# A change to a kernel

A Trainium2 kernel in raw Bass. Each change is traced through the code before it is run; then its result is given, and at the end why.

## The inputs

From the reference program:

~~~python
kernel_name = 'mk_adaln_d1_jaxref_r4_50fd78'
~~~

The reference program's inputs, by name, type and shape:

~~~text
L0_attn_x: float32 [8, 1024, 256]
L0_attn_W_q: float32 [256, 256]
L0_attn_W_k: float32 [256, 256]
L0_attn_W_v: float32 [256, 256]
L0_attn_W_o: float32 [256, 256]
L0_attn_W_down_kv: float32 [256, 64]
L0_attn_W_up_k: float32 [64, 256]
L0_attn_W_up_v: float32 [64, 256]
L0_ffn_w_gate: float32 [704, 256]
L0_ffn_w_up: float32 [704, 256]
L0_ffn_w_down: float32 [256, 704]
L0_c: float32 [8, 256]
L0_wmod: float32 [256, 1536]
~~~

## The kernel

This version passes the check below. Parts that the changes do not touch are left out, as marked.

~~~python
from contextlib import ExitStack
import concourse.bass as bass
from concourse import mybir
F32 = mybir.dt.float32
BF16 = mybir.dt.bfloat16
U32 = mybir.dt.uint32
ALU = mybir.AluOpType
ACT = mybir.ActivationFunctionType
AX = mybir.AxisListType
P = 128
B, S, D = 8, 1024, 256
H, HD, DL = 16, 16, 64
# ... lines 13 to 17 left out
HALF = 512
UH = 4
UNITS = H // UH
TERMS = 6
KROWS = TERMS * HD
# ... lines 23 to 25 left out
VW = 32
# ... lines 27 to 38 left out
def setup_stage(nc, ctx, t, keep):
    st = ctx.enter_context(ExitStack())
    def sb(name, shape, dt):
        return st.enter_context(nc.sbuf_tensor(name, shape, dt))
    def sem(name):
        return st.enter_context(nc.semaphore(name))
# ... lines 45 to 53 left out
    down_ps = st.enter_context(nc.psum_tensor("down_ps", [P, HALF], F32))
    weights_in, c_in = sem("weights_in"), sem("c_in")
    silu_done, wkv_sum, wq_scaled = sem("silu_done"), sem("wkv_sum"), sem("wq_scaled")
    mod_done, turned, turned_copied, down_done, setup_done = (
        sem("mod_done"), sem("turned"), sem("turned_copied"), sem("down_done"), sem("setup_done"))
    block = st.enter_context(nc.Block())
    @block.sync
    def _(sp):
        with nc.allow_non_contiguous_dma("2048 elements, once"):
            for k in range(DC):
                sp.dma_start(c_cols[:, k, :], t["c"][:, k * P:(k + 1) * P].rearrange("b p -> p b")).then_inc(c_in, 16)
        sp.dma_start(wk[:], t["wk"].rearrange("(k p) n -> p k n", p=P)).then_inc(weights_in, 16)
        sp.dma_start(wv[:], t["wv"].rearrange("(k p) n -> p k n", p=P)).then_inc(weights_in, 16)
        sp.dma_start(wd[:], t["w_down_kv"].rearrange("(k p) n -> p k n", p=P)).then_inc(weights_in, 16)
        sp.dma_start(keep["wq"][:], t["wq"].rearrange("(k p) n -> p k n", p=P)).then_inc(weights_in, 16)
        sp.dma_start(keep["wup_k"][:], t["w_up_k"]).then_inc(weights_in, 16)
# ... lines 70 to 75 stand in the diff
        nc.scalar.activation(keep["silu_c"][:], c_cols[:], ACT.Silu).then_inc(silu_done, 1)
    @block.tensor
    def _(pe):
        pe.wait_ge(weights_in, 16 * 8)
        pe.wait_ge(silu_done, 1)
        for j in range(2 * DC):
            for k in range(DC):
                mm = pe.matmul(mod_ps[:, j * B:(j + 1) * B], wmod_lo[:, k, j * P:(j + 1) * P],
                               keep["silu_c"][:, k, :], start=(k == 0), stop=(k == DC - 1))
        mm.then_inc(mod_done, 1)
        pe.wait_ge(wkv_sum, 1)
        for r in range(DC):
            for k in range(DC):
                mm = pe.transpose(turn_ps[:, (k * DC + r) * P:(k * DC + r + 1) * P],
                                  wkv[:, r, k * P:(k + 1) * P], keep["ident"][:])
        mm.then_inc(turned, 1)
# ... lines 92 to 95 left out
                               start=(k == 0), stop=(k == DC - 1))
        mm.then_inc(down_done, 1)
    @block.vector
    def _(dve):
        dve.wait_ge(weights_in, 16 * 8)
        nc.vector.tensor_tensor(wkv[:], wk[:], wv[:], ALU.add).then_inc(wkv_sum, 1)
        dve.wait_ge(mod_done, 1)
        n = DC * B
        nc.vector.tensor_copy(keep["mod_cols"][:, 0:n], mod_ps[:, 0:n]).then_inc(setup_done, 1)
        nc.vector.tensor_scalar(keep["mod_cols"][:, n:2 * n], mod_ps[:, n:2 * n], 1.0, None,
                                ALU.add).then_inc(setup_done, 1)
        dve.wait_ge(turned, 1)
        nc.vector.tensor_copy(wkv_t[:].rearrange("p k n -> p (k n)"), turn_ps[:]).then_inc(turned_copied, 1)
        dve.wait_ge(down_done, 1)
        nc.vector.tensor_copy(keep["wkvd"][:].rearrange("p k n -> p (k n)"),
                              down_ps[:, 0:DC * DL]).then_inc(setup_done, 1)
# ... lines 112 to 117 stand in the diff
    BLOCKS = 8
    RING = 8
    POOL_RESTS = ()
    def sb(name, shape, dt):
# ... lines 122 to 128 stand in the diff
    var_eps = sb("var_eps", [P, TH], F32)
    minus_half = sb("minus_half", [P, TH], F32)
    rstd = sb("rstd", [P, TH], F32)
    minus_mean = sb("minus_mean", [P, TH], F32)
    offset = sb("offset", [P, TH], F32)
    h_t = [sb(f"h_t{i}", [P, DC, HALF], F32) for i in range(2)]
    lat_t = [sb(f"lat_t{i}", [DL, HALF], F32) for i in range(2)]
    rows = sb("rows", [P, 2, S], F32)
    full = sb("full", [P, RING, HALF], F32)
    rest = sb("rest", [P, RING, HALF], F32)
    parts = sb("parts", [P, RING, 3, HALF], BF16)
    v_out = [sb(f"v_out{i}", [P, TH, H, VW], F32) for i in range(2)]
    xt_ps = st.enter_context(nc.psum_tensor("xt_ps", [P, DC, HALF], F32))
    q_ps = st.enter_context(nc.psum_tensor("q_ps", [P, DC, HALF], F32))
    lat_ps = st.enter_context(nc.psum_tensor("lat_ps", [P, HALF], F32))
# ... lines 144 to 150 stand in the diff
        sem("xt_ready"), sem("h_ready"), sem("q_ready"), sem("lat_ready"), sem("lat_copied"),
        sem("k_ready"), sem("v_ready"), sem("v_copied"))
    full_ready, high_ready, rest_ready, middle_ready, low_ready = (
        sem("full_ready"), sem("high_ready"), sem("rest_ready"), sem("middle_ready"), sem("low_ready"))
    lat_free, q_free, k_free = sem("lat_free"), sem("q_free"), sem("k_free")
    inverse_ready, pool_rest_ready = sem("inverse_ready"), sem("pool_rest_ready")
    parts_free = [sem(f"parts_free{i}") for i in range(RING)]
    v_free = [sem(f"v_free{i}") for i in range(2)]
    block = st.enter_context(nc.Block())
    def later(b, hf, n):
        h = hf + n
        return None if isinstance(b, int) and 2 * b + h >= 2 * B else (b + h // 2, h % 2)
    @block.sync
    def _(sp):
        sp.dma_start(rows[:], t["decay_rows"]).then_inc(rows_loaded, 16)
        def load_x(b, hf):
# ... lines 167 to 194 stand in the diff
        for i in range(RING):
            sp.wait_ge(parts_free[i], 16 * (1 + BLOCKS // RING * 2))
        sp.dma_start(keep["toeplitz"][:], t["toeplitz"]).then_inc(toeplitz_loaded, 16)
        load_stack(sp, t, keep["first_low"][0], Q_TERMS, 0, 0, Q_LOW, keep["first_low_loaded"])
        load_stack(sp, t, keep["first_low"][1], K_TERMS, 0, 0, K_LOW, keep["first_low_loaded"])
        steps(B - 1)
        sp.wait_ge(toeplitz_loaded, 16)
        for i in range(RING):
            sp.wait_ge(parts_free[i], 16 * (1 + BLOCKS // RING * 2 * B))
        for i in range(2):
            sp.wait_ge(v_free[i], 16 * UNITS * (1 + B))
    @block.vector
# ... lines 207 to 220 stand in the diff
            for i in range(TH):
                nc.vector.bn_aggr(mean_var[:, i, :], stats[:, i, :]).then_inc(aggr_done, 1)
            dve.wait_ge(aggr_done, TH * (h + 1))
            nc.vector.tensor_scalar(var_eps[:], mean_var[:, :, 1], EPS, None, ALU.add).then_inc(var_ready, 1)
            nc.vector.tensor_scalar(minus_mean[:], mean_var[:, :, 0], -1.0, None, ALU.mult).then_inc(var_ready, 1)
        def splits(b, hf):
            h = 2 * b + hf
            def scaled(n):
                tensor, chunk, version = n // 4, n // 2 % 2, n % 2
                source = (q_ps, k_ps)[tensor]
                if n in POOL_RESTS and h > 0:
                    dve.wait_ge(pool_rest_ready, len(POOL_RESTS) * (h - 1) + POOL_RESTS.index(n) + 1)
                dve.wait_ge((q_ready, k_ready)[tensor], DC * h + chunk + 1)
                op = nc.vector.tensor_tensor(full[:, n % RING, :], source[:, chunk, :],
                                             rows[:, version ^ tensor, hf * HALF:(hf + 1) * HALF], ALU.mult)
                op.then_inc(full_ready, 1)
                if n % 4 == 3:
                    dve.wait_ge(full_ready, BLOCKS * h + n + 1)
                    dve.sem_inc((q_free, k_free)[tensor], 1)
            def without_high(n):
                dve.wait_ge(high_ready, BLOCKS * h + n + 1)
                nc.vector.tensor_tensor(rest[:, n % RING, :], full[:, n % RING, :], parts[:, n % RING, 0, :],
                                        ALU.subtract).then_inc(rest_ready, 1)
            for n in range(BLOCKS + 1):
                if n < BLOCKS:
                    scaled(n)
                if n > 0 and n - 1 not in POOL_RESTS:
                    without_high(n - 1)
                if n == BLOCKS // 2 and later(b, hf, 2):
                    statistics(*later(b, hf, 2))
        def steps(b):
            for hf in range(2):
# ... lines 253 to 270 stand in the diff
                pool.wait_ge(xhat_ready, TH * h)
            nc.gpsimd.tensor_tensor(rstd[:], var_eps[:], minus_half[:], ALU.pow).then_inc(inverse_ready, 1)
            pool.wait_ge(inverse_ready, h + 1)
            nc.gpsimd.tensor_tensor(offset[:], minus_mean[:], rstd[:], ALU.mult).then_inc(rstd_ready, 1)
        def low_parts(b, hf):
            for n in range(BLOCKS):
                nb = BLOCKS * (2 * b + hf) + n
                if n in POOL_RESTS:
                    pool.wait_ge(high_ready, nb + 1)
                    nc.gpsimd.tensor_tensor(rest[:, n % RING, :], full[:, n % RING, :], parts[:, n % RING, 0, :],
                                            ALU.subtract).then_inc(pool_rest_ready, 1)
                pool.wait_ge(middle_ready, nb + 1)
                nc.gpsimd.tensor_tensor(parts[:, n % RING, 2, :], rest[:, n % RING, :], parts[:, n % RING, 1, :],
                                        ALU.subtract).then_inc(low_ready, 1)
                if n == BLOCKS // 2 - 1 and later(b, hf, 2):
# ... lines 286 to 291 stand in the diff
        low_parts(B - 1, 0)
        low_parts(B - 1, 1)
    @block.tensor
    def _(pe):
        def turn(b, hf):
            h = 2 * b + hf
            pe.wait_ge(xhat_ready, TH * (h + 1))
            for i in range(TH):
                for k in range(DC):
                    mm = pe.transpose(xt_ps[:, k, i * P:(i + 1) * P], xhat[hf][:, i, k * P:(k + 1) * P],
                                      keep["ident"][:])
            mm.then_inc(xt_ready, 1)
        def project_q(b, hf):
            h = 2 * b + hf
            pe.wait_ge(h_ready, DC * (h + 1))
            pe.wait_ge(q_free, h + 1)
            for m in range(DC):
                for k in range(DC):
                    mm = pe.matmul(q_ps[:, m, :], keep["wq_s"][:, k, m * P:(m + 1) * P], h_t[hf][:, k, :],
                                   start=(k == 0), stop=(k == DC - 1))
                mm.then_inc(q_ready, 1)
        def latent(b, hf):
            pe.wait_ge(lat_free, 2 * b + hf + 1)
            for k in range(DC):
                mm = pe.matmul(lat_ps[0:DL, :], keep["wkvd"][:, k, :], h_t[hf][:, k, :],
                               start=(k == 0), stop=(k == DC - 1))
            mm.then_inc(lat_ready, 1)
        def project_kv(b, hf):
# ... lines 320 to 322 left out
            for m in range(DC):
                pe.matmul(k_ps[:, m, :], keep["wup_k"][:, m * P:(m + 1) * P], lat_t[hf][:],
                          start=True, stop=True).then_inc(k_ready, 1)
            for i in range(TH):
                at = (v_ps, lat_ps)[i // 2][:, i % 2 * D:(i % 2 + 1) * D]
                mm = pe.matmul(at, lat_t[hf][:, i * P:(i + 1) * P], keep["wup_v"][:], start=True, stop=True)
                if i % 2 == 1:
                    mm.then_inc(v_ready, 1)
        def steps(b):
            for hf in range(2):
                project_q(b, hf)
                latent(b, hf)
                if later(b, hf, 1):
                    turn(*later(b, hf, 1))
                project_kv(b, hf)
        turn(0, 0)
        for b in range(0, B - 1):
            steps(b)
        steps(B - 1)
    @block.scalar
    def _(act):
        for i in range(RING):
            act.sem_inc(parts_free[i], 16)
# ... lines 346 to 352 stand in the diff
            count = held(act, h + 1)
# ... lines 354 to 360 stand in the diff
                                     scale=keep["mod_cols"][:, bass.ds(n_mod + at, 1)]).then_inc(h_ready, 1)
        def normalise(b, hf):
            h = 2 * b + hf
            act.wait_ge(rstd_ready, h + 1)
            for i in range(TH):
                nc.scalar.activation(xhat[hf][:, i, :], x_in[hf][:, i, :], ACT.Identity, bias=offset[:, i:i + 1],
                                     scale=rstd[:, i:i + 1]).then_inc(xhat_ready, 1)
        def copy_latent(b, hf):
            h = 2 * b + hf
            act.wait_ge(lat_ready, h + 1)
# ... lines 371 to 376 stand in the diff
                nc.scalar.activation(
                    v_out[hf][:, 2 * i:2 * i + 2, :, 0:HD],
                    bank[:].rearrange("p (t h c) -> p t h c", t=2, h=H), ACT.Copy).then_inc(v_copied, 1)
            act.wait_ge(v_copied, 2 * (h + 1))
            act.sem_inc(lat_free, 1)
        def high(b, hf, n):
            h = 2 * b + hf
            act.wait_ge(full_ready, BLOCKS * h + n + 1)
            act.wait_ge(parts_free[n % RING], 16 * (BLOCKS // RING * h + n // RING + 1))
            nc.scalar.activation(parts[:, n % RING, 0, :], full[:, n % RING, :], ACT.Copy).then_inc(high_ready, 1)
        def middle(b, hf, n):
            h = 2 * b + hf
            if n in POOL_RESTS:
                act.wait_ge(pool_rest_ready, len(POOL_RESTS) * h + POOL_RESTS.index(n) + 1)
            else:
                others = [i for i in range(BLOCKS) if i not in POOL_RESTS]
                act.wait_ge(rest_ready, len(others) * h + others.index(n) + 1)
            nc.scalar.activation(parts[:, n % RING, 1, :], rest[:, n % RING, :], ACT.Copy).then_inc(middle_ready, 1)
        def steps(b):
            for hf in range(2):
                for n in range(BLOCKS + 1):
                    if n == 6 and later(b, hf, 2):
                        normalise(*later(b, hf, 2))
# ... lines 400 to 405 left out
                    if n == 3 and later(b, hf, 1):
                        modulate(*later(b, hf, 1))
                    if n == 4:
                        copy_v(b, hf)
        normalise(0, 0)
        modulate(0, 0)
        normalise(0, 1)
        for b in range(0, B - 1):
            steps(b)
        steps(B - 1)
    st.close()
def load_stack(sp, t, dst, terms, b, u, version, loaded):
    for n, part in enumerate(terms):
        sp.dma_start(dst[n * HD:(n + 1) * HD],
                     t["splits"][b, version, part, u * UH * HD:(u + 1) * UH * HD, :].rearrange(
                         "(h d) s -> d h s", d=HD)).then_inc(loaded, 16)
def attend_stage(nc, ctx, t, w):
    st = ctx.enter_context(ExitStack())
# ... lines 424 to 430 stand in the diff
    PROBS = 4
    DIAG_EXP = 1
    RING = 3
    LATE = UNITS * B - 2
    OUTS = 4
    OUT_STORES = UH + 1
    def sb(name, shape, dt):
        return st.enter_context(nc.sbuf_tensor(name, shape, dt))
    def sem(name):
        return st.enter_context(nc.semaphore(name))
    low = [[first[0:ROWS]] + [sb(f"{n}_low{i}", [ROWS, UH, S], BF16) for i in range(1, UNITS)]
           for n, first in zip("qk", w["first_low"])]
    up = [[sb(f"{n}_up{i}", [ROWS, UH, S], BF16) for i in range(2)] for n in "qk"]
    v = [sb(f"v{i}", [P, TILES, UH, VW], F32) for i in range(2)]
    probs = sb("probs", [P, PROBS, UH, HALF], F32)
    diag = sb("diag", [P, 2, UH, P], F32)
    shift = sb("shift", [P, 2, UH, HALF], F32)
# ... lines 448 to 450 left out
    row_max = sb("row_max", [P, 2, UH * TILES], F32)
    max_rest = sb("max_rest", [P, UH * TILES], F32)
    max_parts = sb("max_parts", [P, 3, UH * TILES], BF16)
    max_turned = sb("max_turned", [3 * UH * TILES, P], BF16)
    max_whole = sb("max_whole", [UH * TILES, P], F32)
    ident_bf = sb("ident_bf", [P, P], BF16)
# ... lines 457 to 465 left out
    const_loaded, minus_ones_set, ident_ready = sem("const_loaded"), sem("minus_ones_set"), sem("ident_ready")
# ... lines 467 to 478 left out
    maxima_done = sem("maxima_done")
    block = st.enter_context(nc.Block())
    def ring_order_table():
        return {tile: i for i, tile in enumerate(ring_order())}
    def bank_was_free(eng, done, unit, per_unit, i):
        if not (isinstance(unit, int) and per_unit * unit + i < 2):
            eng.wait_ge(done, per_unit * unit + i - 1)
    def ring_order():
        yield "turn", 0
        yield "diagonal", 0, 0
        for unit in range(UNITS * B):
            for g in range(STEPS):
                for h in range(UH):
                    yield "score", unit, g, h
                    if h == 1 and g < STEPS - 1 and is_diagonal(g + 1):
# ... lines 494 to 500 stand in the diff
    def diagonals_before(unit, g):
        return 2 * DIAG * unit + sum(is_diagonal(j) for j in range(g))
    def steps_back(b, u, g, n):
        return (b, u, g - n) if g >= n else (b if u > 0 else b - 1, (u - 1) % UNITS, g - n + STEPS)
# ... lines 505 to 511 stand in the diff
        return (b, u + later, first) if u + later < UNITS else (b + 1, (u + later) % UNITS, first)
    ring_at = ring_order_table()
    @block.sync
    def _(sp):
        sp.dma_start(diag_decay[:], t["diag_decay"]).then_inc(const_loaded, 16)
        def load_low(b, u):
            load_stack(sp, t, low[0][u], Q_TERMS, b, u, Q_LOW, low_loaded[u])
            load_stack(sp, t, low[1][u], K_TERMS, b, u, K_LOW, low_loaded[u])
        def load_up(b, u):
            load_stack(sp, t, up[0][u % 2], Q_TERMS, b, u, Q_UP, up_loaded[u % 2])
            load_stack(sp, t, up[1][u % 2], K_TERMS, b, u, K_UP, up_loaded[u % 2])
        def load_v(b, u):
            sp.dma_start(v[u % 2][:].rearrange("p k h c -> p k (h c)"), t["v"][b, u]).then_inc(v_loaded[u % 2], 16)
        def load_max_rows(unit, u):
            sp.wait_ge(max_turn_copied, 2 * (unit + 1))
            n = UH * TILES
# ... lines 528 to 534 left out
        def load_shift(unit, hf):
# ... lines 536 to 538 left out
            sp.dma_start(shift[:, hf], t["max_whole"].rearrange("(h c) q -> h (c q)", c=TILES)[
                :, hf * HALF:(hf + 1) * HALF].unsqueeze(0).broadcast_to([P, UH, HALF])).then_inc(shift_loaded[hf], 16)
        def store_out(unit, hf):
# ... lines 542 to 544 left out
            for h in range(UH):
                sp.dma_start(t["attn_t"][b, u * UH + h, :, queries],
                             out_t[h * VW:h * VW + HD, n % OUTS, :]).then_inc(out_stored[n % OUTS], 16)
            sp.dma_start(t["sums"][b, u * UH:(u + 1) * UH, queries],
                         out_t[HD:P:VW, n % OUTS, :]).then_inc(out_stored[n % OUTS], 16)
        def step(unit):
# ... lines 551 to 554 left out
            if nonlast:
                load_up((unit + 1) // UNITS, (unit + 1) % UNITS)
                if unit > 0:
                    sp.wait_ge(pv_done, STEPS * unit)
# ... lines 559 to 584 left out
        for unit in range(UNITS * B):
# ... lines 586 to 590 left out
    def _(pool):
# ... lines 592 to 597 left out
        def decay_diagonal(unit, g):
# ... lines 599 to 602 left out
            nc.gpsimd.tensor_tensor(diag[:, g % 2], diag[:, g % 2], diag_decay[:].unsqueeze(1).broadcast_to([P, UH, P]),
# ... lines 604 to 609 left out
                pool.wait_ge(late_decayed, n - 2 * DIAG * LATE + 1)
            if n > 0:
                pool.wait_ge(diag_shifted, n)
            pool.wait_ge(shift_loaded[hf], 16 * (unit + 1))
            nc.gpsimd.tensor_tensor(diag[:, g % 2], diag[:, g % 2], shift[:, hf, :, at:at + P],
                                    ALU.subtract).then_inc(diag_shifted, 1)
        def unit_steps(unit):
            for g in range(DIAG):
                if unit < LATE:
                    decay_diagonal(unit, g)
                shift_diagonal(unit, g)
            for g in range(TILES + DIAG, STEPS):
                if unit < LATE:
                    decay_diagonal(unit, g)
                shift_diagonal(unit, g)
        for unit in range(UNITS * B):
# ... lines 626 to 632 stand in the diff
                pe.wait_ge(ring_drained, at - RING + 1)
            return at % RING
        def max_tile(b, u, i, half):
            unit = UNITS * b + u
            if half == 0:
                if i == 0:
                    pe.wait_ge(low_loaded[u], 16 * 2 * TERMS * (b + 1))
                bank_was_free(pe, maxima_done, unit, MAX_TILES, i)
            h, qb = i // TILES, i % TILES
            mm = pe.matmul(max_ps[:, i % 2, half * HALF:(half + 1) * HALF], low[0][u][0:KROWS, h, qb * P:(qb + 1) * P],
                           low[1][u][0:KROWS, h, half * HALF:(half + 1) * HALF], start=True, stop=True)
            if half == 1:
                mm.then_inc(max_scores_ready, 1)
        def turn_maxima(unit):
            pe.wait_ge(max_parts_ready, 3 * (unit + 1))
            bank = score_ps[:, ring_free("turn", unit), :]
            pe.transpose(bank[0:3 * UH * TILES, 0:P // 2].bitcast(BF16),
                         max_parts[:].rearrange("p t n -> p (t n)"), ident_bf[:])
            pe.transpose(bank[0:UH * TILES, P:2 * P], row_max[:, unit % 2], w["ident"][:]).then_inc(ring_ready, 1)
# ... lines 652 to 670 left out
        def diagonals(b, u, g):
# ... lines 672 to 674 left out
            for h in range(UH):
# ... lines 676 to 678 left out
        def values(b, u, g):
# ... lines 680 to 686 left out
                pe.wait_ge(diag_exp_done, diagonals_before(unit, g + 1))
            pe.wait_ge(ring_drained, ring_at["score", unit, g, UH - 1] + 1)
            for h in range(UH):
                mm = pe.matmul(pv_ps[h * VW:(h + 1) * VW, :], v[u % 2][:, kb, h, :], probs[:, g % PROBS, h, :],
                               start=(kb == 0), stop=(kb == TILES - 1))
            mm.then_inc(pv_done, 1)
        def unit_steps(b, u, first, last):
            unit = UNITS * b + u
            for g in range(STEPS):
                ahead = tiles_of(b, u, g, last)
                for h, halves in enumerate(((0,), (1, 2), (3,), ())):
                    scores(b, u, g, h)
                    if ahead:
                        for j in halves:
                            max_tile(ahead[0], ahead[1], ahead[2] + j // 2, j % 2)
                    if h == 1 and is_diagonal((g + 1) % STEPS) and not (last and g == STEPS - 1):
# ... lines 703 to 709 stand in the diff
                for half in range(2):
# ... lines 711 to 716 stand in the diff
        for u in range(UNITS):
            unit_steps(0, u, u == 0, False)
        for b in range(1, B - 1):
            for u in range(UNITS):
                unit_steps(b, u, False, False)
        for u in range(UNITS):
            unit_steps(B - 1, u, False, u == UNITS - 1)
        for g in range(STEPS - LAG, STEPS):
            values(B - 1, UNITS - 1, g)
    @block.scalar
    def _(act):
        def copy_out(unit, hf):
            n = 2 * unit + hf
            act.wait_ge(pv_done, TILES * (n + 1))
            if n >= OUTS:
                act.wait_ge(out_stored[n % OUTS], 16 * OUT_STORES * (n // OUTS))
# ... lines 733 to 750 left out
        def copy_turned(unit):
# ... lines 752 to 757 left out
            nc.scalar.activation(max_turned[:], bank[0:3 * UH * TILES, 0:P // 2].bitcast(BF16),
                                 ACT.Copy).then_inc(max_turn_copied, 1)
            nc.scalar.activation(max_whole[:], bank[0:UH * TILES, P:2 * P], ACT.Copy).then_inc(max_turn_copied, 1)
            act.wait_ge(max_turn_copied, 2 * (unit + 1))
            act.sem_inc(ring_drained, 1)
        def diagonal_exp(b, u, g):
            unit, at = UNITS * b + u, g % DIAG * P
            act.wait_ge(ring_drained, ring_at["score", unit, g, UH - 1] + 1)
            act.wait_ge(diag_shifted, diagonals_before(unit, g + 1))
            nc.scalar.activation(probs[:, g % PROBS, :, at:at + P], diag[:, g % 2], ACT.Exp).then_inc(diag_exp_done, 1)
        def unit_steps(b, u, first):
            unit = UNITS * b + u
            last = unit == UNITS * B - 1
            for g in range(STEPS):
                if not (first and g < PROBS):
                    act.wait_ge(pv_done, STEPS * unit + g - PROBS + 1)
                for h in range(UH):
                    exp(unit, g, h)
                    if h == 0 and g == 2 and not first:
                        copy_out(unit - 1, 1)
                    if h == 0 and g == TILES + 2:
                        copy_out(unit, 0)
                    if h == DIAG_EXP and not (first and g == 0) and is_diagonal((g - 1) % STEPS):
# ... lines 781 to 787 stand in the diff
        for u in range(UNITS):
            unit_steps(0, u, u == 0)
        for b in range(1, B):
            for u in range(UNITS):
                unit_steps(b, u, False)
        diagonal_exp(B - 1, UNITS - 1, STEPS - 1)
# ... lines 794 to 800 stand in the diff
            count = held(dve, MAX_TILES * (UNITS * b + u) + i + 1)
            dve.wait_ge(const_loaded, 16)
            dve.wait_ge(max_scores_ready, count)
            nc.vector.tensor_tensor_reduce(unread[:, i % 2, :], max_ps[:, i % 2, :], toeplitz[:, at:at + S],
                                           1.0, -3.0e38, ALU.mult, ALU.max,
                                           row_max[:, u % 2, i:i + 1]).then_inc(maxima_done, 1)
        def split_maxima(b, u, part):
            unit, whole = UNITS * b + u, row_max[:, u % 2]
            if part == 0:
                dve.wait_ge(maxima_done, MAX_TILES * (unit + 1))
                nc.vector.tensor_copy(max_parts[:, 0, :], whole).then_inc(max_parts_ready, 1)
            elif part == 1:
                dve.wait_ge(max_parts_ready, 3 * unit + 1)
                nc.vector.tensor_tensor(max_rest[:], whole, max_parts[:, 0, :],
                                        ALU.subtract).then_inc(max_rest_ready, 1)
                nc.vector.tensor_tensor(max_parts[:, 1, :], whole, max_parts[:, 0, :],
                                        ALU.subtract).then_inc(max_parts_ready, 1)
            else:
                dve.wait_ge(max_rest_ready, unit + 1)
                dve.wait_ge(max_parts_ready, 3 * unit + 2)
                nc.vector.tensor_tensor(max_parts[:, 2, :], max_rest[:], max_parts[:, 1, :],
                                        ALU.subtract).then_inc(max_parts_ready, 1)
        def decay_diagonal(b, u, g):
            dve.wait_ge(ring_drained, ring_at["diagonal", UNITS * b + u, g] + 1)
            nc.vector.tensor_tensor(diag[:, g % 2], diag[:, g % 2], diag_decay[:].unsqueeze(1).broadcast_to([P, UH, P]),
# ... lines 826 to 833 stand in the diff
                if n == 0:
                    dve.wait_ge(weights_loaded, 16 * 5)
                    dve.wait_ge(ring_drained, ring_at["score", UNITS * (B - 1) + 1, 0, 0])
                else:
                    dve.wait_ge(weight_step, n)
                quantise_step(nc, n % QUANT_STEPS, weights[n // QUANT_STEPS], weight_buf,
                              weight_scale).then_inc(weight_step, 1)
        def unit_steps(b, u, last):
            unit = UNITS * b + u
            following = (b, u + 1) if u < UNITS - 1 else (b + 1, 0)
            for g in range(STEPS):
                ahead = tiles_of(b, u, g, last)
                for i in range(PER_STEP):
                    if ahead:
                        maxima(ahead[0], ahead[1], ahead[2] + i)
                    if not last and (g, i) in SPLIT_AT:
                        split_maxima(*following, SPLIT_AT.index((g, i)))
                if is_diagonal((g + 1) % STEPS) and LATE <= unit + (g == STEPS - 1) < UNITS * B:
                    decay_diagonal(*steps_on(b, u, g))
                if not ahead:
# ... lines 854 to 859 stand in the diff
            maxima(0, 1, i)
        for u in range(UNITS):
            unit_steps(0, u, False)
        for b in range(1, B - 1):
            for u in range(UNITS):
                unit_steps(b, u, False)
        for u in range(UNITS):
            unit_steps(B - 1, u, u == UNITS - 1)
        dve.wait_ge(weight_step, QUANT_STEPS * len(weights))
        dve.wait_ge(wmod_loaded, 16 * 4)
    st.close()
def in_blocks(v):
    return v.rearrange("p (n c) -> p n c", c=FP4_BLOCK)
def by_block(v):
    return v.unsqueeze(2).broadcast_to([P, v.shape[-1], FP4_BLOCK])
def quantise_step(nc, step, x, buf, scale_part):
# ... lines 876 to 912 left out
def load_inverse(sp, t, w, b, i):
    heads = H // DC
    for k in range(DC):
        sp.dma_start(w["inverse_in"][i % 4][:, k, :], t["inverse"][
            b, k * heads:(k + 1) * heads, i * P:(i + 1) * P].unsqueeze(1).broadcast_to([heads, HD, P])
# ... lines 918 to 920 left out
def feed_setup_stage(nc, ctx, t, w):
    st = ctx.enter_context(ExitStack())
    def sb(name, shape, dt):
        return st.enter_context(nc.sbuf_tensor(name, shape, dt))
    def sem(name):
        return st.enter_context(nc.semaphore(name))
# ... lines 927 to 963 left out
    def _(pool):
        nc.gpsimd.tensor_copy(select[:], w["ident"][0:B, 0:B].unsqueeze(2).broadcast_to([B, B, P])
# ... lines 966 to 968 left out
    def _(pe):
# ... lines 970 to 976 left out
        for i in range(IC):
# ... lines 978 to 980 left out
            for k in range(DC):
                mm = pe.transpose(turn_ps[0:r, n % 2, k * P:(k + 1) * P], wdn[:, k, i * P:i * P + r], w["ident"][:])
            mm.then_inc(w_turned, 1)
            n += 1
        for k, j0 in GU_GROUPS:
            pe.wait_ge(w_copied, n - 1)
            for j in range(j0, min(j0 + 4, GC)):
                mm = pe.transpose(turn_ps[:, n % 2, (j - j0) * P:(j - j0 + 1) * P], wgu[:, j, k * P:(k + 1) * P],
                                  w["ident"][:])
# ... lines 990 to 1040 left out
def feed_stage(nc, ctx, t, w):
# ... lines 1042 to 1053 left out
    def sb(name, shape, dt):
        return st.enter_context(nc.sbuf_tensor(name, shape, dt))
    def sem(name):
        return st.enter_context(nc.semaphore(name))
# ... lines 1058 to 1097 left out
    rows_loaded, gated = sem("mod_rows_loaded"), sem("feed_gated")
# ... lines 1099 to 1115 left out
    def _(sp):
# ... lines 1117 to 1124 left out
        def load_rows(b):
# ... lines 1126 to 1128 left out
            sp.dma_start(w["rows"][:, b % 2], t["mod"][b].unsqueeze(0).broadcast_to([P, 4, D])).then_inc(rows_loaded, 16)
# ... lines 1130 to 1136 left out
    def _(pe):
# ... lines 1138 to 1159 left out
        def turn_hidden(b, i):
            pe.wait_ge(hid_done, TILES * b + i + 1)
            pe.wait_ge(hid_copied, 2 * (TILES * b + i))
            for c in range(IC):
                rows = P if c < IC - 1 else LAST_I
                mm = pe.transpose(hid_ps[0:rows, c * P:(c + 1) * P], hid[i % 2][:, c * P:c * P + rows], w["ident"][:])
            mm.then_inc(hid_turned, 1)
        def turn_input(b, i):
# ... lines 1168 to 1170 left out
            for k in range(DC):
                mm = pe.transpose(turn_ps[:, k * P:(k + 1) * P], h2[i % 4][:, k * P:(k + 1) * P],
                                  w["ident"][:])
# ... lines 1174 to 1269 left out
    def _(pool):
# ... lines 1271 to 1290 left out
        def modulate(b, i):
# ... lines 1292 to 1297 left out
            if b > 0 and i == 0:
                pool.wait_ge(rows_loaded, 16 * b)
# ... lines 1300 to 1329 left out
    def _(dve):
# ... lines 1331 to 1394 left out
        def gate_output(b):
            dve.wait_ge(rows_loaded, 16 * b)
# ... lines 1397 to 1401 left out
        def gate_down(b, part):
            n = IC // 2
            chunks = slice(part * n, (part + 1) * n)
            dve.wait_ge(rows_loaded, 16 * b)
# ... lines 1406 to 1439 left out
def block_kernel(nc, x, wq, wk, wv, wo, w_down_kv, w_up_k, w_up_v, w_gate, w_up, w_down, c, wmod,
                 ident, decay_rows, toeplitz, diag_decay, out, stages="spaf"):
    t = {"x": x, "wq": wq, "wk": wk, "wv": wv, "wo": wo, "w_down_kv": w_down_kv, "w_up_k": w_up_k,
         "w_up_v": w_up_v, "w_gate": w_gate, "w_up": w_up, "w_down": w_down, "c": c, "wmod": wmod,
         "ident": ident, "decay_rows": decay_rows, "toeplitz": toeplitz,
         "diag_decay": diag_decay, "out": out}
    t["splits"] = nc.dram_tensor("splits", (B, 4, 3, D, S), BF16, kind="Internal").ap()
    t["v"] = nc.dram_tensor("v_padded", (B, UNITS, P, TILES, UH * VW), F32, kind="Internal").ap()
    t["attn_t"] = nc.dram_tensor("attn_t", (B, H, HD, S), F32, kind="Internal").ap()
    t["sums"] = nc.dram_tensor("sums_dram", (B, H, S), F32, kind="Internal").ap()
    t["mod"] = nc.dram_tensor("mod_rows", (B, 4, D), F32, kind="Internal").ap()
    t["inverse"] = nc.dram_tensor("inverse_dram", (B, H, S), F32, kind="Internal").ap()
    t["max_whole"] = nc.dram_tensor("max_whole_dram", (UH * TILES, P), F32, kind="Internal").ap()
    with ExitStack() as ctx:
        def sb(stack, name, shape, dt=F32):
            return stack.enter_context(nc.sbuf_tensor(name, shape, dt))
        w = {"ident": sb(ctx, "ident_sb", [P, P]), "silu_c": sb(ctx, "silu_c", [P, DC, B]),
             "wgu": sb(ctx, "wgu", [P, GC, D]), "wdn": sb(ctx, "wdn", [P, DC, FF]),
             "wmod_hi": sb(ctx, "wmod_hi", [P, DC, 4, D])}
        with ExitStack() as middle:
            w["first_low"] = [sb(middle, n + "_low0", [P, UH, S], BF16) for n in "qk"]
            w["first_low_loaded"] = middle.enter_context(nc.semaphore("low_loaded0"))
            w["toeplitz"] = sb(middle, "toeplitz_sb", [P, TOEPLITZ])
            with ExitStack() as front:
                keep = dict(w)
# ... lines 1465 to 1470 stand in the diff
                    project_stage(nc, ctx, t, keep)
            if "a" in stages:
                attend_stage(nc, ctx, t, w)
        if "f" in stages:
            w["rows"] = sb(ctx, "rows_sb", [P, 2, 4, D])
            w["wo"], w["wd_t"] = sb(ctx, "wo", [P, DC, D]), sb(ctx, "wd_t", [P, IC, D])
            w["wo_g"] = sb(ctx, "wo_g", [P, 2, DC, D])
            w["wd_g"] = sb(ctx, "wd_g", [P, 2, IC, D])
            w["attn_in"] = [sb(ctx, f"attn_in{i}", [P, DC, P]) for i in range(4)]
            w["inverse_in"] = [sb(ctx, f"inverse_in{i}", [P, DC, P]) for i in range(4)]
            w["res_in"] = [sb(ctx, f"res_in{i}", [P, D]) for i in range(4)]
            w["tile_loaded"] = [ctx.enter_context(nc.semaphore(f"tile_loaded{i}")) for i in range(4)]
            w["wgu_t"] = sb(ctx, "wgu_t", [P, DC, GU])
            feed_setup_stage(nc, ctx, t, w)
            feed_stage(nc, ctx, t, w)
_INS = ["L0_attn_x", "L0_attn_W_q", "L0_attn_W_k", "L0_attn_W_v", "L0_attn_W_o", "L0_attn_W_down_kv",
        "L0_attn_W_up_k", "L0_attn_W_up_v", "L0_ffn_w_gate", "L0_ffn_w_up", "L0_ffn_w_down", "L0_c", "L0_wmod"]
def constants():
# ... lines 1489 to 1494 left out
    return {
        "ident": np.eye(P, dtype=np.float32),
# ... lines 1497 to 1515 left out
~~~

## The check

Each version is built for the chip and then run in the instruction-level simulator with its race detector on. The run must end, and the outputs must be finite and agree with the reference within bounds. A version can fail by a data race, a semaphore race, a deadlock, NaN or inf, wrong values, a read of memory that it has not written, or a refusal by the build. The simulator fills memory that was never written with NaN and refuses most reads of bytes that still belong to an earlier tile.

## Change 1, to the kernel above

~~~diff
--- before.py
+++ after.py
@@ -70,6 +70,8 @@
         sp.dma_start(keep["wup_v"][:], t["w_up_v"]).then_inc(weights_in, 16)
         sp.dma_start(keep["ident"][:], t["ident"]).then_inc(weights_in, 16)
         sp.dma_start(wmod_lo[:], t["wmod"][:, 0:2 * D].rearrange("(k p) n -> p k n", p=P)).then_inc(weights_in, 16)
+        for hf in range(2):
+            load_tokens(sp, t, keep, 0, hf)
     @block.scalar
     def _(act):
         act.wait_ge(c_in, 16 * DC)
@@ -112,6 +114,9 @@
         nc.vector.tensor_scalar(keep["wq_s"][:], keep["wq"][:], float(D) ** -0.5, None, ALU.mult).then_inc(setup_done, 1)
         dve.wait_ge(setup_done, 4)
     st.close()
+def load_tokens(sp, t, keep, b, hf):
+    sp.dma_start(keep["x_in"][hf][:], t["x"][b, hf * HALF:(hf + 1) * HALF, :].rearrange(
+        "(t p) d -> p t d", p=P)).then_inc(keep["x_loaded"][hf], 16)
 def project_stage(nc, ctx, t, keep):
     st = ctx.enter_context(ExitStack())
     TH = HALF // P
@@ -122,7 +127,7 @@
         return st.enter_context(nc.sbuf_tensor(name, shape, dt))
     def sem(name):
         return st.enter_context(nc.semaphore(name))
-    x_in = [sb(f"x_in{i}", [P, TH, D], F32) for i in range(2)]
+    x_in, x_loaded = keep["x_in"], keep["x_loaded"]
     xhat = [sb(f"xhat{i}", [P, TH, D], F32) for i in range(2)]
     stats = sb("stats", [P, TH, 6], F32)
     mean_var = sb("mean_var", [P, TH, 2], F32)
@@ -144,7 +149,6 @@
     v_ps = st.enter_context(nc.psum_tensor("v_ps", [P, HALF], F32))
     k_ps = st.enter_context(nc.psum_tensor("k_ps", [P, DC, HALF], F32))
     rows_loaded, v_preset, toeplitz_loaded = sem("rows_loaded"), sem("v_preset"), sem("toeplitz_loaded")
-    x_loaded = [sem(f"x_loaded{i}") for i in range(2)]
     stats_done, aggr_done, var_ready, rstd_ready, xhat_ready = (
         sem("stats_done"), sem("aggr_done"), sem("var_ready"), sem("rstd_ready"), sem("xhat_ready"))
     xt_ready, h_ready, q_ready, lat_ready, lat_copied, k_ready, v_ready, v_copied = (
@@ -167,28 +171,28 @@
             h = 2 * b + hf
             if h >= 2:
                 sp.wait_ge(xhat_ready, TH * (h - 1))
-            sp.dma_start(x_in[hf][:], t["x"][b, hf * HALF:(hf + 1) * HALF, :].rearrange(
-                "(t p) d -> p t d", p=P)).then_inc(x_loaded[hf], 16)
+            load_tokens(sp, t, keep, b, hf)
+        def store_v(b, hf):
+            sp.wait_ge(v_copied, 2 * (2 * b + hf) + 2)
+            for u in range(UNITS):
+                sp.dma_start(t["v"][b, u, :, hf * TH:(hf + 1) * TH, :],
+                             v_out[hf][:, :, u * UH:(u + 1) * UH, :].rearrange("p t h c -> p t (h c)")
+                             ).then_inc(v_free[hf], 16)
         def store(b, hf):
             for n in range(BLOCKS):
                 nb = BLOCKS * (2 * b + hf) + n
                 tensor, chunk, version = n // 4, n // 2 % 2, n % 2
                 if n == 2 and later(b, hf, 3):
                     load_x(*later(b, hf, 3))
+                if n == 6:
+                    store_v(b, hf)
                 sp.wait_ge(low_ready, nb + 1)
                 sp.dma_start(t["splits"][b, 2 * tensor + version, :, chunk * P:(chunk + 1) * P,
                                          hf * HALF:(hf + 1) * HALF].rearrange("t p c -> p t c"),
                              parts[:, n % RING]).then_inc(parts_free[n % RING], 16)
-            sp.wait_ge(v_copied, 2 * (2 * b + hf) + 2)
-            for u in range(UNITS):
-                sp.dma_start(t["v"][b, u, :, hf * TH:(hf + 1) * TH, :],
-                             v_out[hf][:, :, u * UH:(u + 1) * UH, :].rearrange("p t h c -> p t (h c)")
-                             ).then_inc(v_free[hf], 16)
         def steps(b):
             for hf in range(2):
                 store(b, hf)
-        load_x(0, 0)
-        load_x(0, 1)
         load_x(1, 0)
         for b in range(0, B - 1):
             steps(b)
@@ -207,14 +211,12 @@
     def _(dve):
         dve.sem_inc(q_free, 1)
         dve.sem_inc(k_free, 1)
-        dve.wait_ge(rows_loaded, 16)
         def statistics(b, hf):
             h = 2 * b + hf
             dve.wait_ge(x_loaded[hf], 16 * b + 16)
             for i in range(TH):
                 nc.vector.bn_stats(stats[:, i, :], x_in[hf][:, i, :]).then_inc(stats_done, 1)
             count = held(dve, TH * (h + 1))
-            dve.wait_ge(rows_loaded, 16)
             dve.wait_ge(stats_done, count)
             if h > 0:
                 dve.wait_ge(rstd_ready, h)
@@ -253,18 +255,14 @@
                 splits(b, hf)
         statistics(0, 0)
         statistics(0, 1)
+        dve.wait_ge(rows_loaded, 16)
         for b in range(0, B - 1):
             steps(b)
         steps(B - 1)
     @block.gpsimd
     def _(pool):
         nc.gpsimd.memset(minus_half[:], -0.5).then_inc(v_preset, 1)
-        for i in range(2):
-            nc.gpsimd.memset(v_out[i][:], 0.0).then_inc(v_preset, 1)
-        pool.wait_ge(v_preset, 3)
-        for i in range(2):
-            nc.gpsimd.memset(v_out[i][:, :, :, HD:HD + 1], 1.0).then_inc(v_preset, 1)
-        pool.wait_ge(v_preset, 5)
+        pool.wait_ge(v_preset, 1)
         def inverse_std(h):
             pool.wait_ge(var_ready, 2 * (h + 1))
             if h > 0:
@@ -286,6 +284,12 @@
                     inverse_std(2 * b + hf + 2)
         inverse_std(0)
         inverse_std(1)
+        for i in range(2):
+            nc.gpsimd.memset(v_out[i][:], 0.0).then_inc(v_preset, 1)
+        pool.wait_ge(v_preset, 3)
+        for i in range(2):
+            nc.gpsimd.memset(v_out[i][:, :, :, HD:HD + 1], 1.0).then_inc(v_preset, 1)
+        pool.wait_ge(v_preset, 5)
         for b in range(0, B - 1):
             low_parts(b, 0)
             low_parts(b, 1)
@@ -346,7 +350,6 @@
         for i in range(2):
             act.sem_inc(v_free[i], 16 * UNITS)
         act.sem_inc(lat_free, 1)
-        act.wait_ge(v_preset, 5)
         n_mod = DC * B
         def modulate(b, hf):
             h = 2 * b + hf
@@ -354,7 +357,6 @@
             for k in range(DC):
                 at = held(act, k * B + b)
                 if k == 0:
-                    act.wait_ge(v_preset, 5)
                     act.wait_ge(xt_ready, count)
                 nc.scalar.activation(h_t[hf][:, k, :], xt_ps[:, k, :], ACT.Identity,
                                      bias=keep["mod_cols"][:, bass.ds(at, 1)],
@@ -371,6 +373,7 @@
             nc.scalar.activation(lat_t[hf][:], lat_ps[0:DL, :], ACT.Copy).then_inc(lat_copied, 1)
         def copy_v(b, hf):
             h = 2 * b + hf
+            act.wait_ge(v_preset, 5)
             act.wait_ge(v_free[hf], 16 * UNITS * (b + 1))
             for i, bank in enumerate((v_ps, lat_ps)):
                 act.wait_ge(v_ready, 2 * h + i + 1)
@@ -424,7 +427,9 @@
     STEPS = 16
     MAX_TILES = UH * TILES
     PER_STEP = MAX_TILES // STEPS
-    AHEAD = MAX_TILES // 2
+    AHEAD = 12
+    OWN_STEPS = (MAX_TILES - AHEAD) // PER_STEP
+    TURN_STEP = OWN_STEPS + 1
     DIAG = 4
     SCORE_TILES = STEPS * UH
     LAG = 2
@@ -494,7 +499,7 @@
                         yield "diagonal", unit, g + 1
                     if h == 1 and g == STEPS - 1 and unit < UNITS * B - 1:
                         yield "diagonal", unit + 1, 0
-                if g == 9 and unit < UNITS * B - 1:
+                if g == TURN_STEP and unit < UNITS * B - 1:
                     yield "turn", unit + 1
     def is_diagonal(g):
         return g % TILES // DIAG == g // TILES
@@ -505,7 +510,7 @@
     def steps_on(b, u, g):
         return (b, u, g + 1) if g < STEPS - 1 else (b if u < UNITS - 1 else b + 1, (u + 1) % UNITS, 0)
     def tiles_of(b, u, g, last):
-        later = 1 if g < STEPS // 2 else 2
+        later = 1 if g < OWN_STEPS else 2
         if last and later == 1 or isinstance(b, int) and UNITS * b + u + later >= UNITS * B:
             return None
         first = (g * PER_STEP + AHEAD) % MAX_TILES
@@ -626,7 +631,6 @@
             unit_steps(unit)
     @block.tensor
     def _(pe):
-        pe.wait_ge(ident_ready, 1)
         def ring_free(*tile):
             at = ring_at[tile]
             if at >= RING:
@@ -703,7 +707,7 @@
                         diagonals(*steps_on(b, u, g))
                 if not (first and g < LAG):
                     values(*steps_back(b, u, g, LAG))
-                if g == 9 and not last:
+                if g == TURN_STEP and not last:
                     turn_maxima(unit + 1)
         def max_tiles(u, n):
             for i in range(n):
@@ -711,6 +715,7 @@
                     max_tile(0, u, i, half)
         max_tiles(0, MAX_TILES)
         pe.wait_ge(minus_ones_set, UNITS + 2)
+        pe.wait_ge(ident_ready, 1)
         turn_maxima(0)
         max_tiles(1, AHEAD)
         diagonals(0, 0, 0)
@@ -781,7 +786,7 @@
                         diagonal_exp(*steps_back(b, u, g, 1))
                     if h == 1 and is_diagonal((g + 1) % STEPS) and not (last and g == STEPS - 1):
                         copy_diagonal(*steps_on(b, u, g))
-                if g == 9 and not last:
+                if g == TURN_STEP and not last:
                     copy_turned(unit + 1)
         copy_turned(0)
         copy_diagonal(0, 0, 0)
@@ -794,7 +799,6 @@
         copy_out(UNITS * B - 1, 1)
     @block.vector
     def _(dve):
-        nc.vector.tensor_copy(ident_bf[:], w["ident"][:]).then_inc(ident_ready, 1)
         dve.wait_ge(const_loaded, 16)
         def maxima(b, u, i):
             at = S - P - i % TILES * P
@@ -826,8 +830,8 @@
                                     ALU.mult).then_inc(late_decayed, 1)
         gu = w["wgu"][:].rearrange("p k n -> p (k n)")
         weights = (w["wdn"][:].rearrange("p k n -> p (k n)"), gu[:, 0:GU], gu[:, GU:2 * GU])
-        SPLIT_AT = ((7, 1), (8, 0), (8, 1))
-        FREE_STEPS = STEPS + STEPS // 2
+        SPLIT_AT = ((OWN_STEPS - 1, 1), (OWN_STEPS, 0), (OWN_STEPS, 1))
+        FREE_STEPS = STEPS + AHEAD // PER_STEP
         def round_weights(step):
             pieces = len(weights) * QUANT_STEPS
             for n in range(pieces * step // FREE_STEPS, pieces * (step + 1) // FREE_STEPS):
@@ -854,6 +858,7 @@
                     round_weights(STEPS * (u - UNITS) + g + FREE_STEPS)
         for i in range(MAX_TILES):
             maxima(0, 0, i)
+        nc.vector.tensor_copy(ident_bf[:], w["ident"][:]).then_inc(ident_ready, 1)
         for i in range(3):
             split_maxima(0, 0, i)
         for i in range(AHEAD):
@@ -1465,6 +1470,8 @@
                 for name, shape in {"wq": [P, DC, D], "wq_s": [P, DC, D], "wup_k": [DL, D], "wup_v": [DL, D],
                                     "wkvd": [P, DC, DL], "mod_cols": [P, 2 * DC * B]}.items():
                     keep[name] = sb(front, name + "_sb", shape)
+                keep["x_in"] = [sb(front, f"x_in{i}", [P, HALF // P, D]) for i in range(2)]
+                keep["x_loaded"] = [front.enter_context(nc.semaphore(f"x_loaded{i}")) for i in range(2)]
                 if "s" in stages:
                     setup_stage(nc, ctx, t, keep)
                 if "p" in stages:
~~~

### Trace

1. Diff in order.
 - Setup's sync queue adds two token loads (`x_in[hf]`, `x_loaded[hf]`), and a new module function `load_tokens` issues them.
 - `x_in` and `x_loaded` move from the project stage to `front`, through `keep`. `load_x` calls the helper, and the two first loads go.
 - `store_v` moves from after the eight block stores to before block 6 (`v_copied`, `v_free`, `v_out`).
 - The vector `rows_loaded` waits become one, before `steps`.
 - The four `v_out` memsets move behind `inverse_std(1)`. The scalar `v_preset` waits move into `copy_v`.
 - Attend: `AHEAD` 16 to 12, with `OWN_STEPS`, `TURN_STEP`, `SPLIT_AT` and `FREE_STEPS` derived. The turn goes from step 9 to `TURN_STEP` in ring order, tensor and scalar code.
 - The `ident_bf` copy and its wait move later.

2. Token loads. Does anyone read `x_in` before the new writer lands? `load_tokens` writes `keep["x_in"][hf]` and increments `keep["x_loaded"][hf]` by 16. In project `x_in, x_loaded = keep["x_in"], keep["x_loaded"]`, so the names are the same objects. `statistics(0, hf)` waits `16 * b + 16` = 16. The Trainium skill says of DMA engines that only the full 16 means all data landed, and 16 is what is awaited. The scalar engine reads `x_in` in `normalise` after `rstd_ready`, which derives from those statistics.

3. Do the loads disturb the setup counts? Setup awaits `weights_in` 16 * 8, with eight loads: wk, wv, wd, wq, wup_k, wup_v, ident, wmod_lo. The tokens use their own semaphores, so 128 still means those eight. Both buffers and semaphores live in `front`, which outlives setup's `st`; closing `st` frees neither.

4. Second load into the same slot: `load_x(1, 0)` has h = 2 and waits `xhat_ready` 4, meaning `normalise(0,0)` finished reading `x_in[0]`; that implies the first load completed, so no two DMAs share `x_loaded[0]` in flight. `load_x(1,1)` comes from store(0,0) at n = 2, h = 3, waiting `xhat_ready` 8. Last: half 15 from half 12. The count in `load_x` is untouched. Space: 8 KiB per partition moves into the setup lifetime; project's total is the same.

5. `rows`. First reader is `scaled`, inside `splits`, reached only from `steps`. `dve.wait_ge(rows_loaded, 16)` stands before the first `steps`, and `statistics` reads only `x_in`, `stats` and `mean_var`. That closes it.

6. Pool order. `memset(minus_half)` increments `v_preset` to 1, and `wait_ge(v_preset, 1)` precedes the `pow` reading it. No other increment is issued by then, so the count has one meaning. The zero memsets give 3, awaited before the one-column memsets, which overlap them; these give 5. The warning about Pool instructions not being a barrier is met by those waits.

7. Could the startup deadlock? Pool now runs `inverse_std(1)` before the `v_out` memsets, and that waits `xhat_ready` 4, from scalar's `normalise(0,0)`. Scalar's old `act.wait_ge(v_preset, 5)` at block start would have closed a cycle, but that line is removed, and the one in `modulate` too. Chain: x loaded, var_ready 2, `inverse_std(0)`, rstd_ready 1, `normalise(0,0)`, xhat_ready 4. Vector `statistics(0,1)` waits rstd_ready 1, giving var_ready 4; then `inverse_std(1)`, memsets, v_preset 5. Nothing in it waits on 5.

8. Does anything touch `v_out` before the presets? The only printed engine writer is `copy_v`, which waits 5 first. `store_v` reads after `v_copied` 2h + 2, raised by activations that follow that wait, so the memset columns are ordered too.

9. `store_v` before block 6: can sync block here while holding back something scalar needs? It waits `v_copied` 2h + 2, from `copy_v` at scalar n == 4 of half h. Scalar's `high` for n = 0..4 of half h needs `parts_free[n]` at 16 * (h + 1), satisfied by stores of half h − 1, all issued earlier. `project_kv` takes k space from vector's n = 7 of half h − 1, which does not wait on half h stores. `v_free[hf]` for b needs stores of batch b − 1, earlier in the queue. Moreover block 5's store needs `middle(5)` through `low_ready`, which waits for the rest of block 5. Half 0: `parts_free` starts at 16 and `v_free` at 64. The last half is the same; the closing waits of 16 * UNITS * 9 per `v_free` and 16 * 17 per `parts_free` still match the issued counts. Scalar lines 400 to 405 are left out.

10. Attend indices. `MAX_TILES` is 32 with `PER_STEP` 2, so `OWN_STEPS` = 10 and `TURN_STEP` = 11. `tiles_of`: g = 0 starts at tile 12; g = 9 at (18 + 12) = 30, tiles 30, 31 of unit + 1; g = 10 at 32 % 32 = 0 of unit + 2; g = 15 at 10, 11. The prelude does `max_tiles(1, AHEAD)` = tiles 0..11 and vector does the same `range(AHEAD)`. No gap or repeat.

11. Splits. `SPLIT_AT` = (9,1), (10,0), (10,1). At (9,1) `maxima` for tile 31 was just issued, and part 0 waits `maxima_done` 32 * (unit + 2), which equals all tiles of units 0 to unit + 1. Could unit + 2's maxima, starting at g = 10 in `row_max[unit % 2]`, overwrite live values? That slot's last readers are splits of `unit` (same queue, one unit earlier and awaited by later parts) and the PE transpose of `unit`. Vector waits `max_scores_ready` from matmuls issued after that transpose, and the TensorE page states matmuls complete in program order. The same covers `max_parts` rewritten for unit + 1.

12. Turn. Ring order yields "turn" after the h loop of g = 11; PE calls `turn_maxima` at the end of g = 11; scalar calls `copy_turned` after its h loop of g = 11. Step 12 is diagonal, so around it: score 11,1; diagonal 12; score 11,2; 11,3; turn; score 12,0. All three sides agree. PE's `turn_maxima` waits parts from vector (10,1), which needs only PE tiles of g ≤ 10. No cycle.

13. Sync lines 551 to 554 and 559 to 584 are left out. The turn stays one step after the first unit + 2 tiles, as 8 and 9 did, so low loads and `load_max_rows` keep their relative need. `copy_out(unit, 0)` at g = 10 now precedes `copy_turned`. It waits only `pv_done` 8 * (2 * unit + 1) and `out_stored` four outputs back, so it does not depend on the turn. Next unit's first scores come after g = 15, so the turn at g = 11 still precedes the use of the shift and row loads.

14. Weight rounding. `FREE_STEPS` = 22. Idle steps: unit 30 with g = 10..15 (six), unit 31 all sixteen. Index for u = 2, g = 10: −32 + 10 + 22 = 0; u = 3, g = 0: 6; g = 15: 21. All pieces are covered once, so `weight_step` reaches its final wait.

15. `ident_bf`. Vector copies it after 32 maxima, which need from PE only `max_tiles(0, 32)`; PE issues those before `pe.wait_ge(ident_ready, 1)`, and the wait stands ahead of `turn_maxima(0)`, the first printed reader. With the old PE wait left at the top this would hang, but the diff deletes it.

16. Weighing: no fault was found. The riskiest new access is scalar's `v_out` write against the delayed Pool memsets, closed by `act.wait_ge(v_preset, 5)` in `copy_v`. The remaining doubt is in the unseen sync lines of attend. The forecast is that it passes.

Verdict before the run: it passes the check (chance of passing: 88 in 100).

### Result

The version passed the check. It also gave the right result on a Trainium2 chip.

## Why change 1 passed

A near version deadlocked:

~~~text
DeadlockException: Deadlock detected!
simulate(): machine quiescent with 33 timeline(s) still parked — deadlock:
  core 0 I-123: parked on SemWait { wait: SyncWait { sync_type: semaphore, id: 120, ant_name: Some("xhat_ready"), wait_mode: sem_ge_imm, wait_value: Some(4), wait_reg: None }, receive_overhead_ns: 0 }
  core 0 I-1348: parked on SemWait { wait: SyncWait { sync_type: semaphore, id: 120, ant_name: Some("xhat_ready"), wait_mode: sem_ge_imm, wait_value: Some(4), wait_reg: None }, receive_overhead_ns: 35 }
[cut]
~~~

From that version to this one:

~~~diff
--- before.py
+++ after.py
@@ -212,5 +212,4 @@
         dve.sem_inc(q_free, 1)
         dve.sem_inc(k_free, 1)
-        dve.wait_ge(rows_loaded, 16)
         def statistics(b, hf):
             h = 2 * b + hf
@@ -219,5 +218,4 @@
                 nc.vector.bn_stats(stats[:, i, :], x_in[hf][:, i, :]).then_inc(stats_done, 1)
             count = held(dve, TH * (h + 1))
-            dve.wait_ge(rows_loaded, 16)
             dve.wait_ge(stats_done, count)
             if h > 0:
@@ -258,4 +256,5 @@
         statistics(0, 0)
         statistics(0, 1)
+        dve.wait_ge(rows_loaded, 16)
         for b in range(0, B - 1):
             steps(b)
@@ -352,5 +351,4 @@
             act.sem_inc(v_free[i], 16 * UNITS)
         act.sem_inc(lat_free, 1)
-        act.wait_ge(v_preset, 5)
         n_mod = DC * B
         def modulate(b, hf):
~~~

The easiest place to break was project's start-up.
- Pool now runs `inverse_std(1)` before the four `v_out` memsets, and for h = 1 `pool.wait_ge(xhat_ready, TH * h)` needs 4.
- Only scalar's `normalise(0, 0)` supplies those four.
- The memsets raise `v_preset` from 1 to 5, so scalar must not need 5 before `normalise(0, 0)`.

The version keeps this right by leaving `act.wait_ge(v_preset, 5)` only in `copy_v`, ahead of the `v_out` writes.

The near version still had that wait at the head of the scalar block. Scalar then waited for memsets queued behind Pool's wait for scalar. The message shows two waits on `xhat_ready` for 4. Three waits in the code fit: Pool's `inverse_std(1)`, sync's `load_x(1, 0)`, whose `TH * (h - 1)` is also 4 at h = 2, and tensor's `turn(0, 0)`, whose `TH * (h + 1)` is 4 at h = 0. The message does not say which two these are; all three need `normalise(0, 0)`. Scalar's own wait falls in the cut part, so it is inferred from the lines that differ.

The rule is that an in-order queue must not wait for an increment that stands behind a wait for that queue's own later work. It comes from the code; the message agrees. In the kernel before the change the memsets preceded `inverse_std(0)`, so the early scalar wait was harmless.

The `rows_loaded` hunks do not bear on the fault: that load waits for nothing. A version differing in hunk 4 alone was not run.

The trace in hindsight. Step 7 decided it. It wrote out the chain from the token load to `xhat_ready` 4 to the memsets, and named the block-start wait whose removal breaks the cycle. That is the near version's deadlock.

Recounted and right: 5 for `v_preset`, 576 for `v_free`, 272 for `parts_free`, tiles 30 and 31 at g = 9, 0 and 1 at g = 10, and 22 idle steps.



Step 13 rested on sync lines left out in attend, and step 9 partly on left-out scalar and `project_kv` lines. The pass settles those doubts for the simulator. The chip run gave the right result, which does not prove that every ordering is safe.

To carry over. When set-up writes are moved later in one engine's queue, list every wait on their semaphore and check that none stands ahead of work which the moved writes, or a wait before them, now need.
